# A change to a kernel

A Trainium2 kernel in Tile for eight cores. Each change is traced through the code before it is run; then its result is given, and at the end why.

## The inputs

From the reference program:

~~~python
kernel_name = 'mk_macaron_d1_jaxref_r4_c7fbf4'
~~~

The reference program's inputs, by name, type and shape, before any split over the cores:

~~~text
L0_attn_hidden_states: bfloat16 [8, 512, 256]
L0_attn_Wq: bfloat16 [256, 256]
L0_attn_bq: bfloat16 [256]
L0_attn_Wk: bfloat16 [256, 256]
L0_attn_bk: bfloat16 [256]
L0_attn_Wv: bfloat16 [256, 256]
L0_attn_bv: bfloat16 [256]
L0_ffn_gamma1: bfloat16 [256]
L0_ffn_Wq: bfloat16 [256, 256]
L0_ffn_bq: bfloat16 [256]
L0_ffn_Wdown: bfloat16 [256, 64]
L0_ffn_bdown: bfloat16 [64]
L0_ffn_Wup: bfloat16 [64, 512]
L0_ffn_bup: bfloat16 [512]
L0_ffn_Wo: bfloat16 [256, 256]
L0_ffn_bo: bfloat16 [256]
L0_ffn_gamma2: bfloat16 [256]
L0_ffn_Wg: bfloat16 [256, 8]
L0_ffn_bg: bfloat16 [8]
L0_ffn_We: bfloat16 [8, 256, 256]
~~~

## The kernel

This version passes the check below.

~~~python
import random
import contextlib
import ml_dtypes
import numpy as np
from concourse import bass, mybir
BF = mybir.dt.bfloat16
F32 = mybir.dt.float32
ALU = mybir.AluOpType
AF = mybir.ActivationFunctionType
AX = mybir.AxisListType
def input_shard_spec():
    return {"L0_attn_hidden_states": (("core_a", "core_b", "hbm"), None, None)}
def kernel(tc, ins, outs):
    nc = tc.nc
    out = outs[0]
    x_in = ins["L0_attn_hidden_states"]
    pe, dve, act, pool, sp = nc.tensor, nc.vector, nc.scalar, nc.gpsimd, nc.sync
    bf = ml_dtypes.bfloat16
    part = np.arange(128)
    par = np.stack([(part // 32) % 2 == q for q in range(2)], 1)
    cst = np.concatenate([np.eye(128), -np.eye(128), par], 1).astype(bf)
    cst_d = nc.inline_tensor(cst, "c_cst")
    col = np.arange(512)
    mask_a = np.stack([((part // 16) % 2 == r) for r in range(2)])
    mask_b = np.stack([np.where((col // 16) % 2 == r, 0.0, -1e30) for r in range(2)])
    mask_d = nc.inline_tensor(np.concatenate([mask_a, mask_b], 1).astype(bf), "c_mask")
    RC = (1 + 1e-6) ** -0.5
    B1, B2, B3, B4 = (1.5, 6, 1.5, 3)
    OPT = (0, 1, 1, 1, 1)
    NZ = (0, 0.0)
    PMASK = [(0, 0, 0, 0, 0, 0, 0, 0), (0, 1, 0, 1, 0, 1, 0, 1), (0, 1, 1, 1, 0, 1, 1, 1), (1, 1, 1, 1, 1, 1, 1, 1)][OPT[1]]
    HBENG = [["dve", "dve"], ["dve", "act"], ["act", "act"]][OPT[4]]
    OENG = [{"pool": 0.65}, {"dve": 0.335}][OPT[2]]
    class Bank:
        def __init__(self):
            self.left, self.slot = 0, None
        def f(self, shape=(512,)):
            t = banks[self.slot]
            return t[:] if len(shape) == 1 else t[:].rearrange(
                "p (a b) -> p a b" if len(shape) == 2 else "p (a b c) -> p a b c", **dict(zip("abc", shape)))
        def h(self):
            return bbanks[self.slot][:]
    class Task:
        __slots__ = ("engs", "fn", "deps", "kids", "acq", "uses", "tail", "n", "ready", "end", "eng", "idx", "spare", "nmm", "bias", "prio", "start", "w", "cols", "kw")
    tasks, writer, readers = [], {}, {}
    bias = [0.0]
    release = {}
    def op(engs, fn, r=(), w=(), spare=0, nmm=1, cols=0, kw=1.0):
        t = Task()
        t.engs, t.fn, t.kids, t.n, t.ready, t.idx, t.spare = engs, fn, [], 0, 0.0, len(tasks), spare
        t.nmm, t.bias, t.w, t.cols, t.kw = nmm, bias[0], w, cols, kw
        deps = {}
        for k in r:
            if k in writer:
                deps[writer[k]] = 1
            t.ready = max(t.ready, release.get(k, 0.0)) if not isinstance(k, Bank) else t.ready
        for k in w:
            if k in writer:
                deps[writer[k]] = 1
            for d in readers.get(k, ()):
                deps[d] = 1
        t.deps = list(deps)
        t.uses = {k for k in list(r) + list(w) if isinstance(k, Bank)}
        t.acq = [k for k in t.uses if k.left == 0]
        for k in t.uses:
            k.left += 1
        for k in r:
            readers.setdefault(k, []).append(t)
        for k in w:
            writer[k] = t
            readers[k] = []
        for d in t.deps:
            d.kids.append(t)
        tasks.append(t)
        return t
    def lat(a, b):
        return 0.19 if a != b else (0.02 if a == "pe" else 0.13)
    def run():
        rng = random.Random(NZ[0])
        for t in reversed(tasks):
            c = min(t.engs.values())
            t.tail = c + max([0.19 + k.tail for k in t.kids], default=0.0)
            t.prio = t.tail + t.bias + (rng.gauss(0.0, NZ[1]) if NZ[1] else 0.0)
        names = ["pe", "dve", "act", "pool"]
        free = dict.fromkeys(names, 0.0)
        slots = [(0.0, k) for k in range(8)]
        pend = {t: len(t.deps) for t in tasks}
        avail = [t for t in tasks if not t.deps]
        now, order, done = 0.0, [], 0
        tick, seen, warm = 1.64, 0.0, 0
        slot, block = 62, 0.0
        def at(t, e):
            return max([t.ready] + [d.end + lat(d.eng, e) for d in t.deps])
        while done < len(tasks):
            nxt, hit = [], False
            nfree = sum(1 for f, _ in slots if f <= now)
            for e in names:
                if free[e] > now:
                    nxt.append(free[e])
                    continue
                best = None
                for t in avail:
                    if e not in t.engs:
                        continue
                    a = at(t, e)
                    if a > now:
                        nxt.append(a)
                        continue
                    if t.acq and nfree < len(t.acq) + t.spare:
                        continue
                    mine = now + t.engs[e]
                    if any(max(free[o], at(t, o), now) + c < mine - 1e-9 for o, c in t.engs.items() if o != e):
                        nxt.extend(max(free[o], at(t, o)) for o in t.engs if o != e)
                        continue
                    if best is None or t.prio > best.prio:
                        best = t
                if best is None:
                    continue
                t = best
                hit = True
                t.eng, t.end = e, now + t.engs[e]
                t.start = now
                if e == "pe":
                    while now >= tick:
                        warm = (warm + 1) if seen >= 3060 else 0
                        tick, seen = tick + 3.4133, 0.0
                    seen += t.cols * t.kw
                    if t.cols:
                        t.end = now + t.engs[e] - t.cols / 1200 + t.cols / (1200 if not warm else 2400 if warm == 1 else 1950)
                        free[e] = t.end
                    for _ in range(2 * t.nmm):
                        slot += 1
                        if slot % 256 == 0:
                            here = now + t.engs[e] * _ / (2 * t.nmm)
                            wait = max(0.0, block + 3.65 - here)
                            block = here + wait
                            t.end += wait
                    free[e] = t.end
                free[e] = t.end
                avail.remove(t)
                done += 1
                slots.sort()
                for b in t.acq:
                    b.slot = slots.pop(0)[1]
                nfree -= len(t.acq)
                for b in t.uses:
                    b.left -= 1
                    if b.left == 0:
                        slots.append((t.end + 0.2, b.slot))
                order.append(t)
                for k in t.kids:
                    pend[k] -= 1
                    if pend[k] == 0:
                        avail.append(k)
                        nxt.append(at(k, e))
            if not hit:
                nxt.extend(f for f, _ in slots)
                now = min(x for x in nxt if x > now)
        with tc.manual_schedule():
            for t in order:
                t.fn(t.eng)
    with contextlib.ExitStack() as stack:
        cp = stack.enter_context(tc.sbuf_pool(name="const", bufs=1))
        x0 = cp.tile([128, 4, 256], BF, name="x0")
        xv = x_in.rearrange("o (i p) d -> p (o i) d", p=128)
        act.dma_start(out=x0[:, 0, :], in_=xv[:, 0, :])
        def wload(name, shape, src, eng):
            t = cp.tile(shape, BF, name=name)
            eng.dma_start(out=t[:], in_=src)
            return t
        I = lambda n: ins["L0_" + n]
        row = lambda n: I(n).rearrange("(o n) -> o n", o=1)
        chunk = lambda n: I(n).rearrange("(c p) n -> p c n", p=128)
        colv = lambda n: I(n).rearrange("(c p) -> p c", p=128)
        cst_t = wload("cst", [128, 258], cst_d[:, :], sp)
        ident, nident, mkb = cst_t[:, 0:128], cst_t[:, 128:256], cst_t[:, 256:258]
        act.dma_start(out=x0[:, 1:4, :], in_=xv[:, 1:4, :])
        act.preload_act_table_set("natural_log_exp_and_others")
        g1b = wload("g1b", [128, 2], colv("ffn_gamma1"), sp)
        Wd = wload("Wd", [128, 2, 64], chunk("ffn_Wdown"), sp)
        Wq = wload("Wq", [128, 2, 256], chunk("ffn_Wq"), pool)
        bd = wload("bd", [64, 1], I("ffn_bdown").rearrange("(p o) -> p o", o=1), pool)
        Wu = cp.tile([65, 512], BF, name="Wu")
        sp.dma_start(out=Wu[0:64], in_=I("ffn_Wup")[:, :])
        sp.dma_start(out=Wu[64:65], in_=row("ffn_bup"))
        bq = wload("bq", [1, 256], row("ffn_bq"), sp)
        msk = wload("msk", [2, 640], mask_d[:, :], sp)
        mA, mB = msk[:, 0:128], msk[:, 128:640]
        bo = cp.tile([128, 256], BF, name="bo")
        pool.dma_start(out=bo[:], in_=row("ffn_bo").to_broadcast([128, 256]))
        Wo = wload("Wo", [128, 2, 256], chunk("ffn_Wo"), sp)
        g2b = wload("g2b", [128, 2], colv("ffn_gamma2"), sp)
        Wg = wload("Wg", [128, 2, 8], chunk("ffn_Wg"), sp)
        bgB = cp.tile([128, 8], BF, name="bgB")
        sp.dma_start(out=bgB[:], in_=row("ffn_bg").to_broadcast([128, 8]))
        We = cp.tile([128, 8, 2, 256], BF, name="We")
        for e in range(8):
            sp.dma_start(out=We[:, e], in_=I("ffn_We")[e].rearrange("(c p) n -> p c n", p=128))
        aWq = wload("aWq", [128, 2, 256], chunk("attn_Wq"), sp)
        aWk = wload("aWk", [128, 2, 256], chunk("attn_Wk"), sp)
        aWv = wload("aWv", [128, 2, 256], chunk("attn_Wv"), sp)
        abq = wload("abq", [128, 2], colv("attn_bq"), sp)
        abk = wload("abk", [128, 2], colv("attn_bk"), sp)
        abv = wload("abv", [1, 256], row("attn_bv"), sp)
        ones = cp.tile([128, 128], BF, name="ones")
        dve.memset(ones[:], 1.0)
        eps_t = cp.tile([128, 3], F32, name="eps")
        epss = {}
        for k, v in enumerate((RC * RC * 1e-11, 1e-5, 256e-6)):
            dve.memset(eps_t[:, k:k + 1], v)
            epss[v] = eps_t[:, k:k + 1]
        hdTs, VTs, qps = [], [], []
        for s in range(4):
            t = cp.tile([65, 128], BF, name=f"hdT{s}")
            dve.memset(t[64:65, :], 1.0)
            hdTs.append(t)
            t = cp.tile([128, 8, 32, 2], BF, name=f"qp{s}")
            dve.memset(t[:, :, 16:32, :], 0.0)
            qps.append(t)
        for s in range(4):
            t = cp.tile([128, 16, 48], BF, name=f"VT{s}")
            pool.memset(t[:, :, 32:48], 1.0)
            VTs.append(t)
        pp = stack.enter_context(tc.psum_pool(name="ps", bufs=1))
        banks = [pp.tile([128, 512], F32, name=f"bank{k}") for k in range(8)]
        bbanks = [b[:].bitcast(BF) for b in banks]
        def f32(name, src, key, at, eng="dve"):
            t = cp.tile(list(src.shape), F32, name=name)
            release[key + "b"] = at
            op({eng: 0.1}, lambda e: (dve if e == "dve" else pool).tensor_copy(out=t[:], in_=src), [key + "b"], [key])
            return t
        release.update({("x0", 0): 2.3, ("x0", 1): 3.4, ("x0", 2): 3.4, ("x0", 3): 3.4, "cst": 3.0, "Wdb": 4.3, "Wqb": 4.6, "Wu": 5.8,
                        "bq": 6.5, "msk": 7.2, "bo": 6.5, "Wo": 8.0, "Wgb": 9.5, "bgB": 9.5, "Web": 16.0, "aW": 18.5})
        g1 = f32("g1", g1b[:], "g1", 3.6)
        for c in range(2):
            op({"dve": 0.1}, lambda e, c=c: dve.tensor_scalar(out=Wd[:, c, :], in0=Wd[:, c, :], scalar1=g1[:, c:c + 1], scalar2=RC, op0=ALU.mult, op1=ALU.mult), ["g1", "Wdb"], ["Wd" + "01"[c]])
        for c in range(2):
            op({"dve": 0.15}, lambda e, c=c: dve.tensor_scalar(out=Wq[:, c, :], in0=Wq[:, c, :], scalar1=g1[:, c:c + 1], scalar2=RC, op0=ALU.mult, op1=ALU.mult), ["g1", "Wqb"], ["Wq" + "01"[c]])
        bdf = f32("bdf", bd[:], "bdf", 5.2)
        g2 = f32("g2", g2b[:], "g2", 9.0, "pool")
        for c in range(2):
            op({"pool": 0.15}, lambda e, c=c: pool.tensor_scalar(out=Wg[:, c, :], in0=Wg[:, c, :], scalar1=g2[:, c:c + 1], scalar2=16.0, op0=ALU.mult, op1=ALU.mult), ["g2", "Wgb"], ["Wg" + "01"[c]])
        for ex in range(8):
            for c in range(2):
                op({"pool": 0.53}, lambda e, ex=ex, c=c: pool.tensor_scalar(out=We[:, ex, c, :], in0=We[:, ex, c, :], scalar1=g2[:, c:c + 1], scalar2=0.0, op0=ALU.mult, op1=ALU.add), ["g2", "Web"], [("We", ex, c)])
        mk = f32("mk", mkb, "mk", 3.2, "pool")
        abqf = f32("abqf", abq[:], "abqf", 19.5, "pool")
        abkf = f32("abkf", abk[:], "abkf", 19.5, "pool")
        mbq = cp.tile([128, 2, 2], F32, name="mbq")
        for c in range(2):
            op({"pool": 0.2}, lambda e, c=c: pool.tensor_tensor(out=mbq[:, :, c], in0=mk[:], in1=abqf[:, c:c + 1].to_broadcast([128, 2]), op=ALU.mult), ["mk", "abqf"], [("mbq", c)])
        def wide(t):
            v = t[:]
            while len(v.shape) > 2:
                v = v.rearrange("p a b c -> p (a b c)" if len(v.shape) == 4 else "p a b -> p (a b)")
            return v.bitcast(mybir.dt.uint32)
        E_ = {"dve": dve, "act": act, "pool": pool}
        def copy(e, out, in_):
            (act.copy if e == "act" else E_[e].tensor_copy)(out=out, in_=in_)
        def scale(e, out, in_, s):
            if e == "act":
                act.activation(out=out, in_=in_, func=AF.Copy, scale=s)
            else:
                E_[e].tensor_scalar(out=out, in0=in_, scalar1=s, scalar2=None, op0=ALU.mult)
        tiles = {}
        def T(name, i, shape, dt=BF):
            if (name, i) not in tiles:
                tiles[name, i] = cp.tile(shape, dt, name=f"{name}_{i}")
            return tiles[name, i]
        def stats(xt, kx, i):
            st, mv = T("st", i, [128, 6], F32), T("mv", i, [128, 2], F32)
            op({"dve": 0.335}, lambda e: dve.bn_stats(out=st[:], in_=xt[:, i, :]), [kx], [("st", i)])
            op({"dve": 0.075}, lambda e: dve.bn_aggr(out=mv[:], in_=st[:]), [("st", i)], [("mv", i)])
            return mv
        def rsqrt(i, name, src, ksrc, eps):
            t, r = T(name + "l", i, [128, 1], F32), T(name, i, [128, 1], F32)
            op({"act": 0.19}, lambda e: act.activation(out=t[:], in_=src, func=AF.Ln, bias=epss[eps]), [ksrc], [(name + "l", i)])
            op({"act": 0.1}, lambda e: act.activation(out=r[:], in_=t[:], func=AF.Exp, scale=-0.5), [(name + "l", i)], [(name, i)])
            return r
        def norm(xt, kx, i, mv, r, kr, hb, eng):
            if eng == "dve":
                op({"dve": 0.32}, lambda e: dve.tensor_scalar(out=hb[:], in0=xt[:, i, :], scalar1=mv[:, 0:1], scalar2=r[:], op0=ALU.subtract, op1=ALU.mult), [kx, ("mv", i), kr], [("hb", i)])
            else:
                nb = T("nb", i, [128, 1], F32)
                op({"dve": 0.07}, lambda e: dve.scalar_tensor_tensor(out=nb[:], in0=mv[:, 0:1], scalar=-1.0, in1=r[:], op0=ALU.mult, op1=ALU.mult), [("mv", i), kr], [("nb", i)])
                op({"act": 0.4}, lambda e: act.activation(out=hb[:], in_=xt[:, i, :], func=AF.Identity, scale=r[:], bias=nb[:]), [kx, ("nb", i), kr], [("hb", i)])
        def transpose_in(hb, khb, i, name):
            hT = T(name, i, [128, 2, 128])
            ps = Bank()
            def tr(e):
                for c in range(2):
                    pe.transpose(ps.h()[:, 128 * c:128 * c + 128], hb[:, 128 * c:128 * c + 128], ident)
            op({"pe": 0.215}, tr, [khb, "cst"], [ps], nmm=2, cols=256, kw=1.0)
            op({"act": 0.28, "dve": 0.2}, lambda e: copy(e, hT[:].rearrange("p c n -> p (c n)"), ps.h()[:, 0:256]), [ps], [(name, i)])
            return hT
        def ffn(xt, nx, xo, no, i):
            kx = (nx, i)
            K = lambda n: (n, i)
            W = lambda name, shape, dt=BF: T(name, i, shape, dt)
            hdT, VT, qp = hdTs[i], VTs[i], qps[i]
            mv = stats(xt, kx, i)
            rsc = rsqrt(i, "rsc", mv[:, 1:2], K("mv"), RC * RC * 1e-11)
            hb = W("hb", [128, 256])
            norm(xt, kx, i, mv, rsc, K("rsc"), hb, HBENG[0])
            hT = transpose_in(hb, K("hb"), i, "hT")
            pd, pq, pk = Bank(), Bank(), Bank()
            def f_hd(e):
                for c in range(2):
                    pe.matmul(pd.f()[0:64, 0:128], lhsT=Wd[:, c, :], rhs=hT[:, c, :], start=c == 0, stop=c == 1)
            op({"pe": 0.22}, f_hd, [K("hT"), "Wd0", "Wd1"], [pd], nmm=2, cols=256, kw=1.0)
            op({"act": 0.25}, lambda e: act.activation(out=hdT[0:64, :], in_=pd.f()[0:64, 0:128], func=AF.Identity, bias=bdf[:, 0:1]), [pd, "bdf"], [K("hdT")])
            def f_q(e):
                for c in range(2):
                    pe.matmul(pq.f()[:, 0:256], lhsT=hT[:, c, :], rhs=Wq[:, c, :], start=False, stop=c == 1)
            op({"pe": 0.2}, lambda e: pe.matmul(pq.f()[:, 0:256], lhsT=ones[0:1, :], rhs=bq[0:1, :], start=True, stop=False), ["bq", K("hb")], [pq], cols=256, kw=0.01)
            op({"pe": 0.43}, f_q, [K("hT"), "Wq0", "Wq1"], [pq], nmm=2, cols=512, kw=1.0)
            op({"act": 0.28, "dve": 0.335}, lambda e: copy(e, qp[:, :, 0:16, :].rearrange("p y d q -> p y q d"), pq.f((16, 2, 16))[:, 0:8]), [pq], [K("qp")])
            op({"pe": 0.43}, lambda e: pe.matmul(pk.f(), lhsT=hdT[:], rhs=Wu[:], start=True, stop=True), [K("hdT"), "Wu"], [pk], cols=512, kw=0.5)
            kv = W("kv", [128, 8, 32, 2])
            op({"act": 0.48, "dve": 0.6}, lambda e: copy(e, kv[:].rearrange("p y d q -> p y q d"), pk.f((8, 2, 32))), [pk], [K("kv")])
            qT, kvT = W("qT", [128, 32, 16]), W("kvT", [128, 32, 16])
            op({"dve": 0.33}, lambda e: dve.transpose(out=wide(qT).rearrange("p (t y) -> p y t", y=8), in_=wide(qp).rearrange("p (y d) -> p y d", d=32)), [K("qp")], [K("qT")])
            op({"dve": 0.33}, lambda e: dve.transpose(out=wide(kvT).rearrange("p (t y) -> p y t", y=8), in_=wide(kv).rearrange("p (y d) -> p y d", d=32)), [K("kv")], [K("kvT")])
            S = Bank()
            op({"pe": 0.43}, lambda e: pe.matmul(S.f((16, 32)), lhsT=mA, rhs=mB.rearrange("p (n c) -> p n c", c=32), start=True, stop=False, skip_group_check=True), ["msk", K("qp")], [S], cols=512, kw=0.02)
            def f_s(e):
                sf = S.f((16, 32))
                for pr in range(16):
                    for b in range(4):
                        r = slice(32 * b, 32 * b + 16)
                        pe.matmul(sf[32 * b:32 * b + 32, pr, :], lhsT=qT[r, 2 * pr:2 * pr + 2, :], rhs=kvT[r, 2 * pr:2 * pr + 2, :], start=False, stop=False, skip_group_check=True)
            op({"pe": 0.5}, f_s, [K("qT"), K("kvT")], [S], nmm=64, cols=0, kw=1.0)
            mx = W("mx", [128, 16])
            op({"dve": 0.6}, lambda e: dve.tensor_reduce(out=mx[:], in_=S.f((16, 32)), axis=AX.X, op=ALU.max), [S], [K("mx")])
            op({"dve": 0.6}, lambda e: dve.transpose(out=VT[:, :, 0:32], in_=kvT[:].rearrange("p t h -> p (t h)")), [K("kvT")], [K("VT")])
            op({"pe": 0.43}, lambda e: pe.matmul(S.f((16, 32)), lhsT=nident, rhs=mx[:].unsqueeze(2).to_broadcast([128, 16, 32]), start=False, stop=True, skip_group_check=True), [K("mx")], [S], cols=512)
            Ex, ET = W("E", [128, 8, 32, 2]), W("ET", [128, 8, 32, 2])
            op({"act": 0.48}, lambda e: act.activation(out=Ex[:].rearrange("p y c q -> p y q c"), in_=S.f((8, 2, 32)), func=AF.Exp, scale=0.25), [S], [K("E")])
            op({"dve": 0.33}, lambda e: dve.transpose(out=wide(ET), in_=wide(Ex)), [K("E")], [K("ET")])
            PO = Bank()
            def f_av(e):
                po = PO.f((16, 32))
                for pr in range(16):
                    for b in range(4):
                        r = slice(32 * b, 32 * b + 32)
                        pe.matmul(po[r, pr, :], lhsT=VT[r, pr, 16:48], rhs=ET[r, pr // 2, :, pr % 2], start=pr == 0, stop=True, skip_group_check=True)
            op({"pe": 0.5}, f_av, [K("VT"), K("ET")], [PO], nmm=64, cols=0, kw=1.0)
            Ot, Os = W("Ot", [128, 16, 32], F32), W("Os", [128, 256])
            op({"dve": 0.6}, lambda e: dve.transpose(out=Ot[:], in_=PO.f((32, 16)).rearrange("p t h -> p h t")), [PO], [K("Ot")])
            rc = W("rc", [128, 16], F32)
            op({"dve": 0.165}, lambda e: dve.reciprocal(out=rc[:], in_=Ot[:, :, 16]), [K("Ot")], [K("rc")])
            op(OENG, lambda e: E_[e].tensor_tensor(out=Os[:].rearrange("p (h d) -> p h d", d=16), in0=Ot[:, :, 0:16], in1=rc[:].unsqueeze(2).to_broadcast([128, 16, 16]), op=ALU.mult), [K("Ot"), K("rc")], [K("Os")])
            OsT = transpose_in(Os, K("Os"), i, "OsT")
            rs = rsqrt(i, "rs", mv[:, 1:2], K("mv"), 1e-5)
            nm, u = W("nm", [128, 1], F32), W("u", [128, 256], F32)
            op({"pool": 0.23}, lambda e: pool.tensor_scalar(out=nm[:], in0=mv[:, 0:1], scalar1=rs[:], scalar2=-1.0, op0=ALU.mult, op1=ALU.mult), [K("mv"), K("rs")], [K("nm")])
            op({"pool": 0.53}, lambda e: pool.tensor_scalar(out=u[:], in0=xt[:, i, :], scalar1=rs[:], scalar2=nm[:], op0=ALU.mult, op1=ALU.add), [kx, K("nm"), K("rs")], [K("u")])
            op({"pool": 0.65}, lambda e: pool.tensor_tensor(out=u[:], in0=u[:], in1=bo[:], op=ALU.add), ["bo", K("u")], [K("u")])
            PY = Bank()
            def f_wo(e):
                for c in range(2):
                    pe.matmul(PY.f()[:, 0:256], lhsT=OsT[:, c, :], rhs=Wo[:, c, :], start=c == 0, stop=c == 1)
            op({"pe": 0.43}, f_wo, [K("OsT"), "Wo"], [PY], nmm=2, cols=512, kw=1.0)
            x1, ss, junk = W("x1", [128, 256]), W("ss", [128, 1], F32), W("junk", [128, 256])
            op({"dve": 0.335}, lambda e: dve.tensor_tensor(out=x1[:], in0=PY.f()[:, 0:256], in1=u[:], op=ALU.add), [PY, K("u")], [K("x1")])
            x1T = transpose_in(x1, K("x1"), i, "x1T")
            op({"act": 0.4}, lambda e: act.activation(out=junk[:], in_=x1[:], func=AF.Square, accum_out=ss[:]), [K("x1")], [K("ss"), K("junk")])
            r2 = rsqrt(i, "r2", ss[:], K("ss"), 256e-6)
            z = W("z", [128, 256], F32)
            op({"pool": 0.4}, lambda e: pool.tensor_scalar(out=z[:], in0=x1[:], scalar1=0.5, scalar2=0.0, op0=ALU.mult, op1=ALU.add), [K("x1")], [K("z")])
            op({"pool": 0.65}, lambda e: pool.tensor_tensor(out=z[:], in0=z[:], in1=xt[:, i, :], op=ALU.add), [kx, K("z")], [K("z")])
            pg = Bank()
            def f_g(e):
                p = pg.f()[:, 0:8]
                for c in range(2):
                    pe.matmul(p, lhsT=x1T[:, c, :], rhs=Wg[:, c, :], start=c == 0, stop=c == 1)
            op({"pe": 0.13}, f_g, [K("x1T"), "Wg0", "Wg1"], [pg], nmm=2, cols=0, kw=1.0)
            lg, gm, ge, gs = W("lg", [128, 8], F32), W("gm", [128, 1], F32), W("ge", [128, 8]), W("gs", [128, 1], F32)
            op({"dve": 0.075}, lambda e: dve.scalar_tensor_tensor(out=lg[:], in0=pg.f()[:, 0:8], scalar=r2[:], in1=bgB[:], op0=ALU.mult, op1=ALU.add), [pg, K("r2"), "bgB"], [K("lg")])
            op({"dve": 0.075}, lambda e: dve.tensor_reduce(out=gm[:], in_=lg[:], axis=AX.X, op=ALU.max, negate=True), [K("lg")], [K("gm")])
            op({"act": 0.2}, lambda e: act.activation(out=ge[:], in_=lg[:], func=AF.Exp, bias=gm[:], accum_out=gs[:]), [K("lg"), K("gm")], [K("ge"), K("gs")])
            op({"dve": 0.08}, lambda e: dve.reciprocal(out=gs[:], in_=gs[:]), [K("gs")], [K("gs")])
            op({"dve": 0.07}, lambda e: dve.tensor_scalar(out=gs[:], in0=gs[:], scalar1=r2[:], scalar2=8.0, op0=ALU.mult, op1=ALU.mult), [K("gs"), K("r2")], [K("gs")])
            gB, PM = Bank(), Bank()
            hg = W("hg", [128, 8, 2, 128])
            def f_gb(e):
                for ex in range(8):
                    pe.transpose(gB.h()[:, 128 * ex:128 * ex + 128], ge[:, ex:ex + 1].to_broadcast([128, 128]), ident)
            op({"pe": 0.86}, f_gb, [K("ge")], [gB], nmm=8, cols=1024, kw=1.0)
            for q in range(4):
                es = slice(2 * q, 2 * q + 2)
                def f_hg(e, q=q, es=es):
                    g = gB.h()[:, 256 * q:256 * q + 256].rearrange("p (a n) -> p a n", a=2)
                    dve.tensor_tensor(out=hg[:, es], in0=x1T[:].unsqueeze(1).to_broadcast([128, 2, 2, 128]), in1=g.unsqueeze(2).to_broadcast([128, 2, 2, 128]), op=ALU.mult)
                def f_m(e, q=q):
                    for ex in range(2 * q, 2 * q + 2):
                        for c in range(2):
                            pe.matmul(PM.f()[:, 0:256], lhsT=hg[:, ex, c, :], rhs=We[:, ex, c, :], start=(ex == 0 and c == 0), stop=(ex == 7 and c == 1))
                op({"dve": 0.335}, f_hg, [gB, K("x1T")], [("hg", i, q)])
                op({"pe": 0.86}, f_m, [("hg", i, q)] + [("We", x, c) for x in range(2 * q, 2 * q + 2) for c in range(2)], [PM], nmm=4, cols=1024, kw=1.0)
            op({"dve": 0.335}, lambda e: dve.scalar_tensor_tensor(out=xo[:, i, :], in0=PM.f()[:, 0:256], scalar=gs[:], in1=z[:], op0=ALU.mult, op1=ALU.add), [PM, K("z"), K("gs")], [(no, i)])
        qm = cp.tile([128, 2, 2, 512], BF, name="qm")
        kT = cp.tile([128, 2, 512], BF, name="kT")
        va = cp.tile([128, 4, 256], BF, name="va")
        Pr = cp.tile([128, 4, 4, 8, 128], BF, name="Pr")
        def attn_in(xt, nx, i):
            n0 = 128 * i
            K = lambda n: (n, i)
            kx = (nx, i)
            mv = stats(xt, kx, i)
            rs = rsqrt(i, "rs", mv[:, 1:2], K("mv"), 1e-5)
            hb = T("hb", i, [128, 256])
            norm(xt, kx, i, mv, rs, K("rs"), hb, HBENG[1])
            hT = transpose_in(hb, K("hb"), i, "hT")
            pqk, pv = [Bank(), Bank()], Bank()
            for qk, W in ((0, aWq), (1, aWk)):
                def f_qk(e, qk=qk, W=W):
                    p = pqk[qk].f((4, 128))
                    for c2 in range(2):
                        for c in range(2):
                            pe.matmul(p[:, c2], lhsT=W[:, c, 128 * c2:128 * c2 + 128], rhs=hT[:, c, :], start=c == 0, stop=c == 1, skip_group_check=True)
                op({"pe": 0.35}, f_qk, [K("hT"), "aW"], [pqk[qk]], nmm=4, cols=512)
            for par in range(2):
                def f_qm(e, par=par):
                    dve.scalar_tensor_tensor(out=qm[:, par, :, n0:n0 + 128], in0=pqk[0].f((4, 128))[:, 0:2], scalar=mk[:, par:par + 1], in1=mbq[:, par].unsqueeze(2).to_broadcast([128, 2, 128]), op0=ALU.mult, op1=ALU.add)
                op({"dve": 0.335}, f_qm, [pqk[0], "mk", ("mbq", 0), ("mbq", 1)], [("qm", i, par)])
            for c2 in range(2):
                op({"act": 0.25}, lambda e, c2=c2: act.activation(out=kT[:, c2, n0:n0 + 128], in_=pqk[1].f((4, 128))[:, c2], func=AF.Identity, bias=abkf[:, c2:c2 + 1]), [pqk[1], "abkf"], [("kT", i, c2)])
            def f_v(e):
                p = pv.f()[:, 0:256]
                for c in range(2):
                    pe.matmul(p, lhsT=hT[:, c, :], rhs=aWv[:, c, :], start=c == 0, stop=False)
                pe.matmul(p, lhsT=ones[0:1, :], rhs=abv[0:1, :], start=False, stop=True)
            op({"pe": 0.64}, f_v, [K("hT"), "aW"], [pv], nmm=3, cols=770, kw=0.7)
            op({"act": 0.28, "dve": 0.335}, lambda e: copy(e, va[:, i, :], pv.f()[:, 0:256]), [pv], [K("va")])
        nu = [0]
        def unit(mt, nt):
            s = nu[0] % 4
            nu[0] += 1
            K = lambda n: (n, s)
            U = [Bank(), Bank()]
            def f_u(e):
                for c in range(2):
                    for par in range(2):
                        for r in range(2):
                            pe.matmul(U[r].f((4, 128))[:, 2 * c + par, :], lhsT=kT[64 * r:64 * r + 64, c, 128 * mt:128 * mt + 128],
                                      rhs=qm[64 * r:64 * r + 64, par, c, 128 * nt:128 * nt + 128], start=(c == 0 and par == 0), stop=False, skip_group_check=True)
            op({"pe": 0.43}, f_u, [("kT", mt, 0), ("kT", mt, 1)] + [("qm", nt, p) for p in range(2)], U, spare=OPT[3], nmm=8, cols=512)
            sb, m1, m3 = T("sb", s, [128, 4, 128]), T("m1", s, [128, 4, 128]), T("m3", s, [128, 128])
            E = T("Ea", s, [128, 8, 128])
            ls, r_ = T("ls", s, [128, 128], F32), T("ra", s, [128, 128])
            op({"act": 0.48, "dve": 0.6}, lambda e: copy(e, sb[:].rearrange("p g n -> p (g n)"), U[1].f()), [U[1]], [K("sb")])
            if nu[0] % 4 < OPT[0]:
                sa = T("sa", s, [128, 4, 128])
                op({"act": 0.48, "dve": 0.6}, lambda e: copy(e, sa[:].rearrange("p g n -> p (g n)"), U[0].f()), [U[0]], [K("sa")])
                op({"dve": 0.335}, lambda e: dve.tensor_tensor(out=m1[:], in0=sa[:], in1=sb[:], op=ALU.max), [K("sa"), K("sb")], [K("m1")])
            else:
                op({"dve": 0.6}, lambda e: dve.tensor_tensor(out=m1[:], in0=U[0].f((4, 128)), in1=sb[:], op=ALU.max), [U[0], K("sb")], [K("m1")])
            op({"dve": 0.2}, lambda e: dve.tensor_tensor(out=m1[:, 0:2], in0=m1[:, 0:2], in1=m1[:, 2:4], op=ALU.max), [K("m1")], [K("m1")])
            op({"dve": 0.13}, lambda e: dve.tensor_tensor(out=m3[:], in0=m1[:, 0], in1=m1[:, 1], op=ALU.max), [K("m1")], [K("m3")])
            for r in range(2):
                op({"pe": 0.43}, lambda e, r=r: pe.matmul(U[r].f((4, 128)), lhsT=nident, rhs=m3[:].unsqueeze(1).to_broadcast([128, 4, 128]), start=False, stop=True, skip_group_check=True), [K("m3")], [U[r]], cols=512)
                op({"act": 0.48}, lambda e, r=r: act.activation(out=E[:, 4 * r:4 * r + 4], in_=U[r].f((4, 128)), func=AF.Exp, scale=1.0 / 16), [U[r]], [("Ea", s, r)])
            for r in range(2):
                def f_sum(e, r=r):
                    for g in range(4 * r, 4 * r + 4):
                        pe.matmul(U[0].f()[:, 0:128], lhsT=ident, rhs=E[:, g, :], start=g == 0, stop=g == 7, skip_group_check=True)
                op({"pe": 0.43}, f_sum, [("Ea", s, r)], [U[0]], nmm=4, cols=512, kw=1.0)
            op({"act": 0.16}, lambda e: act.activation(out=ls[:], in_=U[0].f()[:, 0:128], func=AF.Ln), [U[0]], [K("ls")])
            op({"act": 0.2}, lambda e: act.activation(out=r_[:], in_=ls[:], func=AF.Exp, scale=-1.0), [K("ls")], [K("ra")])
            for r in range(2):
                op([{"dve": 0.335}, {"pool": 1.15}][PMASK[2 * (s % 4) + r]], lambda e, r=r: E_[e].tensor_tensor(out=Pr[:, mt, nt, 4 * r:4 * r + 4], in0=E[:, 4 * r:4 * r + 4], in1=r_[:].unsqueeze(1).to_broadcast([128, 4, 128]), op=ALU.mult), [("Ea", s, r), K("ra")], [("Pr", mt, nt, r)])
        def ctx(xt, nx, xo, no, nt):
            ps = Bank()
            def f_c(e):
                for r in range(2):
                    for c in range(2):
                        for par in range(2):
                            g = 4 * c + 2 * r + par
                            for mt in range(4):
                                pe.matmul(ps.f()[:, 32 * g:32 * g + 32], lhsT=Pr[:, mt, nt, 4 * r + 2 * c + par, :], rhs=va[:, mt, 32 * g:32 * g + 32], start=mt == 0, stop=mt == 3, skip_group_check=True)
            op({"pe": 0.86}, f_c, [("Pr", m, nt, r) for m in range(4) for r in range(2)] + [("va", m) for m in range(4)], [ps], nmm=32, cols=200, kw=4)
            op({"dve": 0.335}, lambda e: dve.tensor_tensor(out=xo[:, nt, :], in0=ps.f()[:, 0:256], in1=xt[:, nt, :], op=ALU.add), [ps, (nx, nt)], [(no, nt)])
        xa = cp.tile([128, 4, 256], F32, name="xa")
        xb = cp.tile([128, 4, 256], F32, name="xb")
        xc = cp.tile([128, 4, 256], BF, name="xc")
        for i in range(4):
            bias[0] = B1 * (3 - i)
            ffn(x0, "x0", xa, "xa", i)
            attn_in(xa, "xa", i)
        for m, n in [(0, 0), (1, 0), (0, 1), (1, 1), (2, 0), (2, 1), (0, 2), (1, 2), (2, 2), (3, 0), (3, 1), (3, 2), (0, 3), (1, 3), (2, 3), (3, 3)]:
            bias[0] = B2 * (3 - n) + B3 * (3 - m)
            unit(m, n)
        for n in range(4):
            bias[0] = B4 * (3 - n)
            ctx(xa, "xa", xb, "xb", n)
            ffn(xb, "xb", xc, "xc", n)
        run()
        every = cp.tile([128, 4, 8, 256], BF, name="every")
        ov = out.rearrange("r (i p) d -> p i r d", p=128)
        with tc.collective(replica_groups=[list(range(8))], shared_outs=[every[:]], sems=4) as cc:
            incs = []
            for i in range(4):
                incs.append(cc.remote_dma_broadcast_einops(every[:, i], xc[:, i, :], remote_sem=cc.sems[i], repeat="R p f -> S p R f"))
            for i in range(4):
                cc.wait_inc(cc.sems[i], incs[i], acquire=[every[:, i]])
        for i in range(4):
            for k, eng in ((0, sp), (1, act)):
                eng.dma_start(out=ov[:, i, 4 * k:4 * k + 4, :], in_=every[:, i, 4 * k:4 * k + 4, :])
~~~

## The check

Each version is built for the chip and then run in the instruction-level simulator with its race detector on. The run must end, and the outputs must be finite and agree with the reference within bounds. A version can fail by a data race, a semaphore race, a deadlock, NaN or inf, wrong values, a read of memory that it has not written, or a refusal by the build. The simulator fills memory that was never written with NaN and refuses most reads of bytes that still belong to an earlier tile. Tile gives a tile its slot at its first write; tiles of one tag take their slots in the order in which the code first writes them, while other ready work may be reordered; a deadlock over slots is found when the kernel is built.

## Change 1, to the kernel above

~~~diff
--- before.py
+++ after.py
@@ -3,6 +3,8 @@
 import ml_dtypes
 import numpy as np
 from concourse import bass, mybir
+from concourse.libnrt import CoreAddress
+from concourse.replica_groups import get_dma_mask_from_physical, logical_to_physical_core_id
 BF = mybir.dt.bfloat16
 F32 = mybir.dt.float32
 ALU = mybir.AluOpType
@@ -499,11 +501,19 @@
         every = cp.tile([128, 4, 8, 256], BF, name="every")
         ov = out.rearrange("r (i p) d -> p i r d", p=128)
         with tc.collective(replica_groups=[list(range(8))], shared_outs=[every[:]], sems=4) as cc:
-            incs = []
-            for i in range(4):
-                incs.append(cc.remote_dma_broadcast_einops(every[:, i], xc[:, i, :], remote_sem=cc.sems[i], repeat="R p f -> S p R f"))
-            for i in range(4):
-                cc.wait_inc(cc.sems[i], incs[i], acquire=[every[:, i]])
-        for i in range(4):
-            for k, eng in ((0, sp), (1, act)):
-                eng.dma_start(out=ov[:, i, 4 * k:4 * k + 4, :], in_=every[:, i, 4 * k:4 * k + 4, :])
+            for arm in tc.SwitchCoreId([mybir.EngineType.Pool, mybir.EngineType.SP, mybir.EngineType.Activation], n=128):
+                rank = arm.logical % 8
+                phys = [logical_to_physical_core_id(arm.logical - rank + r, arm.node_id_4) for r in range(8)]
+                to = CoreAddress.from_physical(phys[0])
+                masks = [get_dma_mask_from_physical(p, phys[0]) for p in phys]
+                if rank:
+                    for i in range(4):
+                        cc.remote_dma(every[:, i, rank], xc[:, i, :], remote_sem=cc.sems[i], pid=to.pnc, routing_id=to.rid, dma_engine_mask=masks[rank])
+                else:
+                    cc.wait_entry_barrier(synchronizes=[every[:]])
+                    for i in range(4):
+                        cc.wait_inc(cc.sems[i], sum(m.bit_count() for m in masks[1:]), acquire=[every[:, i]])
+                    for i in range(4):
+                        sp.dma_start(out=ov[:, i, 0, :], in_=xc[:, i, :])
+                        act.dma_start(out=ov[:, i, 1:4, :], in_=every[:, i, 1:4, :])
+                        sp.dma_start(out=ov[:, i, 4:8, :], in_=every[:, i, 4:8, :])
~~~

### Trace

1. The hunks in order.
   - Imports: `CoreAddress`, `get_dma_mask_from_physical` and `logical_to_physical_core_id` are added. No buffer is touched.
   - Removed: four `cc.remote_dma_broadcast_einops` calls, the list `incs`, four `cc.wait_inc(cc.sems[i], incs[i], ...)`, and the eight output DMAs that every core issued.
   - Added: `tc.SwitchCoreId([Pool, SP, Activation], n=128)`. Arms with `rank` nonzero send with `cc.remote_dma`. Arms with `rank` zero wait for the entry barrier, wait on four semaphores, and issue twelve output DMAs.
   - Buffers: `every` [128, 4, 8, 256], `xc` [128, 4, 256], `ov`, `cc.sems[0..3]`. No PSUM bank, tag or tile shape changes.

2. Arm arithmetic. For `arm.logical` = 0, `rank` = 0 and `phys` covers logical cores 0..7. For logical 5, `rank` = 5 and the base is 5 - 5 = 0, so `phys` again covers 0..7. For logical 127, `rank` = 7 and the base is 120, giving 120..127. Sender and receiver therefore form the same `phys` list within a group of eight. `to` is always the group's rank 0 and `masks[r]` is always the mask from `phys[r]` to `phys[0]`. The n = 128 arms fit 16 chips of eight cores, the node size that the Trainium skill's overview page gives. The index closes.

3. Destination of each send. `every[:, i, rank]` has shape [128, 256] and `xc[:, i, :]` has shape [128, 256], both BF. Rank 1, i = 0 lands in row block 1 of part 0. Rank 4, i = 2 lands in block 4 of part 2. Rank 7, i = 3 lands in block 7 of part 3. No two senders share bytes. Seven senders times four parts fill `every[:, i, 1:8]`. Block 0 on rank 0 is never written.

4. Is block 0 read? The output lines are `ov[:, i, 0, :]` from `xc[:, i, :]`, `ov[:, i, 1:4, :]` from `every[:, i, 1:4, :]`, and `ov[:, i, 4:8, :]` from `every[:, i, 4:8, :]`. Blocks 1..3 and 4..7 are exactly the received ones, and block 0 of the output comes from the core's own `xc`. `acquire=[every[:, i]]` names block 0 too, but it is an ordering claim and not a data read in the printed lines. The never-written question closes for `every` on rank 0.

5. Shapes of the output DMAs. `ov` is "p i r d", so `ov[:, i, 0, :]` is [128, 256], matching `xc[:, i, :]`. `ov[:, i, 1:4, :]` is [128, 3, 256] and `ov[:, i, 4:8, :]` is [128, 4, 256], both matching their sources. They are plain BF copies from SP and ACT, which the Trainium skill's DMA page assigns to HWDGE. The dtypes match the passing output lines, so no cast appears.

6. Semaphore count. Receiver: `sum(m.bit_count() for m in masks[1:])`, the seven senders. Each sender increments `cc.sems[i]` once per part. The DMA page says each participating engine posts its own strongly ordered +1 after its data. A send limited to a mask of m engines posting popcount(m) fits that. With k engines per sender the full value is the sum over all seven, so a wait for the sum cannot pass until all increments have come. Could increments of another part fill the count? Part i uses only `cc.sems[i]`, with four semaphores for four parts, so no. Whether the builder counts per mask bit is in code left out; `remote_dma` takes the mask itself, and the wait uses the same masks.

7. Does a send reach `every` before rank 0 is ready? Rank 0 issues `cc.wait_entry_barrier(synchronizes=[every[:]])` explicitly because it makes no send. Nothing on rank 0 wrote or read `every` earlier in the kernel: it is a fresh `cp.tile` named for this purpose, with no earlier tenant. The sender side's entry wait is inside `cc.remote_dma`, not printed, as it was inside the removed broadcast. No overlap with earlier bytes on the receiver appears.

8. `xc` as source. The writer is the last `dve.scalar_tensor_tensor(out=xo[:, i, :], ...)` of `ffn(xb, "xb", xc, "xc", n)`, traced before the switch. Both `cc.remote_dma(..., xc[:, i, :], ...)` and `sp.dma_start(out=ov[:, i, 0, :], in_=xc[:, i, :])` read it under the same name, and Tile tracks that write. The engine list of the switch holds Pool, SP and Activation, which are the issuers used in the arms; DVE and PE do nothing inside. That closes the read.

9. Cycle search. Ranks 1..7 wait for nothing from rank 0 but the entry barrier. Rank 0 waits for the barrier and then for their increments. Rank 0 sends nothing, and no sender waits on `cc.sems[i]`, so no ring of waits forms. On a sender, semaphores 0..3 get no increments, and no wait is left there either. This also closes on the Trainium skill's hang page, since no crossbar transpose runs beside the remote writes: the `dve.transpose` and `pe.transpose` calls are not DMA transposes.

10. What do ranks 1..7 leave in `out`? The removed lines wrote `ov` on every core. The added ones write `ov` only under `else`, that is on rank 0. On the other seven cores `out` stays unwritten. If the check compares every core's copy, it holds NaN there. If the check takes the full result from the first core, nothing is missing: blocks 0..7 and parts 0..3 are all covered, 4 × (1 + 3 + 4) = 32 blocks. The kernel prints only an `input_shard_spec` and no placement for the output, so the deciding lines are left out. The rewrite into a gather with a full output on rank 0 fits a result read from one core.

11. Row order. `ov` row r is block r, filled by rank r = `arm.logical % 8`. The removed broadcast placed sources by "R", the rank in `list(range(8))`. Input sharding over core_a, core_b, hbm is eight-way, and the order is the same as long as group rank equals logical index modulo 8. `replica_groups=[list(range(8))]` supports that.

12. Weighing. Indices, shapes, counts, the source's writer and the barrier all close on printed lines. The largest open risk is the unwritten `out` on seven cores, which would show as NaN. Next come the builder's handling of a masked remote DMA inside a switch and its count. The riskiest new access is the read of `every[:, i, 1:4]` and `[4:8]`, closed by `cc.wait_inc(..., acquire=[every[:, i]])` with the full sum. The forecast is a narrow pass.

Verdict before the run: it passes the check (chance of passing: 56 in 100).

### Result

The version passed the check.

## Why change 1 passed

A near version read memory that it had not written, or went out of bounds:

~~~text
concourse.bass_interp.WorkerFailure: Worker process crashed during simulation: 2 (exit code 1), 7 (exit code 1), 8 (exit code 1)
Worker 2 raised RuntimeError: Attempt to read data for sbuf tensor every_2761 (id: 211) accessed memory that's uninitialized
(The other workers' errors are in this exception's `raised`, and on stderr.)
~~~

From that version to this one:

~~~diff
--- before.py
+++ after.py
@@ -502,18 +502,18 @@
         ov = out.rearrange("r (i p) d -> p i r d", p=128)
         with tc.collective(replica_groups=[list(range(8))], shared_outs=[every[:]], sems=4) as cc:
-            for arm in tc.SwitchCoreId([mybir.EngineType.Pool], n=128):
+            for arm in tc.SwitchCoreId([mybir.EngineType.Pool, mybir.EngineType.SP, mybir.EngineType.Activation], n=128):
                 rank = arm.logical % 8
                 phys = [logical_to_physical_core_id(arm.logical - rank + r, arm.node_id_4) for r in range(8)]
                 to = CoreAddress.from_physical(phys[0])
                 masks = [get_dma_mask_from_physical(p, phys[0]) for p in phys]
-                for i in range(4):
-                    if rank:
+                if rank:
+                    for i in range(4):
                         cc.remote_dma(every[:, i, rank], xc[:, i, :], remote_sem=cc.sems[i], pid=to.pnc, routing_id=to.rid, dma_engine_mask=masks[rank])
-                if rank == 0:
+                else:
                     cc.wait_entry_barrier(synchronizes=[every[:]])
                     for i in range(4):
                         cc.wait_inc(cc.sems[i], sum(m.bit_count() for m in masks[1:]), acquire=[every[:, i]])
-        for i in range(4):
-            sp.dma_start(out=ov[:, i, 1:4, :], in_=every[:, i, 1:4, :])
-            act.dma_start(out=ov[:, i, 4:8, :], in_=every[:, i, 4:8, :])
-            sp.dma_start(out=ov[:, i, 0, :], in_=xc[:, i, :])
+                    for i in range(4):
+                        sp.dma_start(out=ov[:, i, 0, :], in_=xc[:, i, :])
+                        act.dma_start(out=ov[:, i, 1:4, :], in_=every[:, i, 1:4, :])
+                        sp.dma_start(out=ov[:, i, 4:8, :], in_=every[:, i, 4:8, :])
~~~

The easiest place to break was the read of `every` on the seven senders. Only rank 0 receives anything: `cc.remote_dma(every[:, i, rank], ...)` always targets `phys[0]`. So `every` is never written on ranks 1 to 7, and any read of it there meets uninitialized bytes. Here the reads `in_=every[:, i, 1:4, :]` and `in_=every[:, i, 4:8, :]` stand under `else:`, so only rank 0 runs them.

On rank 0 they follow `cc.wait_inc(cc.sems[i], sum(m.bit_count() for m in masks[1:]), acquire=[every[:, i]])`. That call holds no engine; it makes this core's later reads of `every[:, i]` wait for the count, inside that arm. Blocks 1 to 7 are what the seven senders fill, and block 0 is taken from `xc`.

The near version kept the same sends and the same waits but placed the three `dma_start` lines after the switch, where every core runs them. Its message, "Attempt to read data for sbuf tensor every_2761 ... uninitialized", fits that: the workers named, 2, 7 and 8, crashed, and worker 2's error is the one printed. Which arm each worker ran is not printed; a sender is likely. Adding SP and Activation to `SwitchCoreId` goes with moving their DMAs into the arm.

On a chip. No chip run of this version is shown, and a pass in the simulator leaves that open.

The trace in hindsight. The forecast was right. Steps 3 and 4 decided it for rank 0, and step 10 placed the output writes "only under `else`"; the trace did not name the read on the senders that this placement avoids. Step 9 says of a sender "no wait is left there either": false at the kernel's end, because the join pads the other arms up to the largest total and every announced count is waited for. It still forms no ring, since nothing there blocks a send that rank 0 needs. Steps 6, 7 and 10 rested on code left out: the count per mask bit, the senders' entry wait and which cores' `out` is compared. The pass settles for the simulator that the count is met and that unwritten `out` on seven cores does not fail the check.

To carry over. When an all-to-all broadcast becomes a gather to one rank, list which cores receive each block, and check that every read of the receive buffer sits in an arm whose core was sent those bytes and follows that arm's `wait_inc` with `acquire=`.
